# A change to a kernel

A Trainium2 kernel in Tile. Each change is traced through the code before it is run; then its result is given, and at the end why.

## The reference

~~~python
import numpy as np
import jax
import jax.numpy as jnp
def _softmax(x, axis=-1):
    return jax.nn.softmax(x, axis=axis)
def _gelu(x):
    return jax.nn.gelu(x, approximate=True)
def _silu(x):
    return jax.nn.silu(x)
def _sigmoid(x):
    return jax.nn.sigmoid(x)
def _layernorm(x, axis=-1, eps=1e-05):
    m = jnp.mean(x, axis=axis, keepdims=True)
    v = jnp.var(x, axis=axis, keepdims=True)
    return (x - m) / jnp.sqrt(v + eps)
def _scatter_add(tgt, idx, src, axis=0):
    return tgt.at[idx].add(src)
def _segment_sum(src, seg, n):
    return jax.ops.segment_sum(src, seg, n)
kernel_name = 'mk_xattn_seq_d1_seqx_r4_bc1146'
def setup_inputs(seed: int=0):
    np.random.seed(seed)
    _w = jnp.asarray
    def _rec_inputs():
        import jax
        import jax.numpy as jnp
        _rk = jax.random.key(seed)
        x = -0.0003929 + 0.9999 * jax.random.normal(jax.random.fold_in(_rk, 1), (32, 112, 512), jnp.float32)
        _lenS = 112 - jax.random.randint(jax.random.fold_in(_rk, 7), (32,), 0, max(1, 112 // 4) + 1, jnp.int32)
        _lenS2 = 375 - jax.random.randint(jax.random.fold_in(_rk, 8), (32,), 0, max(1, 375 // 4) + 1, jnp.int32)
        _ctx_2048P = jax.random.normal(jax.random.fold_in(_rk, 11), (32, 16, 512), jnp.float32)
        _ctx_2048c = jax.random.dirichlet(jax.random.fold_in(_rk, 511), 0.3 * jnp.ones((16,), jnp.float32), (32, 375))
        _ctx_2048t = jnp.einsum('bsk,bkd->bsd', _ctx_2048c, _ctx_2048P)
        _ctx_2048t = _ctx_2048t * jax.lax.rsqrt(jnp.mean(jnp.square(_ctx_2048t)) + 1e-12) * 0.953939
        ctx_2048 = -8.57375e-05 + 0.999917 * (_ctx_2048t + 0.3 * jax.random.normal(jax.random.fold_in(_rk, 611), (32, 375, 512), jnp.float32))
        _validS = jnp.arange(112)[None, :] < _lenS[:, None]
        _validS2 = jnp.arange(375)[None, :] < _lenS2[:, None]
        _causal = jnp.tril(jnp.ones((112, 112), dtype=bool))
        mask_BxS2_bf1 = jnp.ones((32, 375), dtype=bool)
        return (x, ctx_2048, mask_BxS2_bf1)
    x, ctx_2048, mask_BxS2_bf1 = _rec_inputs()
    def _L0_xattn_setup():
        import jax, jax.numpy as jnp
        import numpy as np
        HIDDEN = 512
        HEADS = 16
        HEAD_DIM = HIDDEN // HEADS
        LN_EPS = 1e-05
        GATE_INIT = 0.5
        def _layer_norm(x, gamma, beta):
            mu = jnp.mean(x, axis=-1, keepdims=True)
            var = jnp.mean(jnp.square(x - mu), axis=-1, keepdims=True)
            return (x - mu) * jax.lax.rsqrt(var + LN_EPS) * gamma + beta
        key = jax.random.key(seed)
        ks = jax.random.split(key, 8)
        B, T_TEXT, T_AUDIO = (4, 512, 375)
        s = 0.02
        return {'hidden_states': jax.random.normal(ks[0], (B, T_TEXT, HIDDEN), jnp.float32), 'audio_kv': jax.random.normal(ks[1], (B, T_AUDIO, HIDDEN), jnp.float32), 'audio_attention_mask': jnp.ones((B, T_AUDIO), dtype=bool), 'Wq': jax.random.normal(ks[2], (HIDDEN, HIDDEN), jnp.float32) * s, 'Wk': jax.random.normal(ks[3], (HIDDEN, HIDDEN), jnp.float32) * s, 'Wv': jax.random.normal(ks[4], (HIDDEN, HIDDEN), jnp.float32) * s, 'Wo': jax.random.normal(ks[5], (HIDDEN, HIDDEN), jnp.float32) * s, 'ln_gamma': jnp.ones((HIDDEN,), jnp.float32), 'ln_beta': jnp.zeros((HIDDEN,), jnp.float32), 'gate': jnp.array([GATE_INIT], jnp.float32)}
    _L0_xattn_all = _L0_xattn_setup()
    _L0_xattn_in = {k: v for k, v in _L0_xattn_all.items() if k in ('Wq', 'Wk', 'Wv', 'Wo', 'ln_gamma', 'ln_beta', 'gate')}
    del _L0_xattn_all
    return {'x': x, 'ctx_2048': ctx_2048, 'mask_BxS2_bf1': mask_BxS2_bf1, 'L0_xattn_Wq': _L0_xattn_in['Wq'], 'L0_xattn_Wk': _L0_xattn_in['Wk'], 'L0_xattn_Wv': _L0_xattn_in['Wv'], 'L0_xattn_Wo': _L0_xattn_in['Wo'], 'L0_xattn_ln_gamma': _L0_xattn_in['ln_gamma'], 'L0_xattn_ln_beta': _L0_xattn_in['ln_beta'], 'L0_xattn_gate': _L0_xattn_in['gate']}
def reference(x, ctx_2048, mask_BxS2_bf1, L0_xattn_Wq, L0_xattn_Wk, L0_xattn_Wv, L0_xattn_Wo, L0_xattn_ln_gamma, L0_xattn_ln_beta, L0_xattn_gate):
    import jax
    import jax.numpy as jnp
    def _L0_xattn_ref(hidden_states, audio_kv, audio_attention_mask, Wq, Wk, Wv, Wo, ln_gamma, ln_beta, gate):
        import jax, jax.numpy as jnp
        import numpy as np
        HIDDEN = 512
        HEADS = 16
        HEAD_DIM = HIDDEN // HEADS
        LN_EPS = 1e-05
        GATE_INIT = 0.5
        def _layer_norm(x, gamma, beta):
            mu = jnp.mean(x, axis=-1, keepdims=True)
            var = jnp.mean(jnp.square(x - mu), axis=-1, keepdims=True)
            return (x - mu) * jax.lax.rsqrt(var + LN_EPS) * gamma + beta
        B, Tt, D = hidden_states.shape
        Ta = audio_kv.shape[1]
        scale = HEAD_DIM ** (-0.5)
        a = _layer_norm(audio_kv, ln_gamma, ln_beta)
        Q = (hidden_states @ Wq.T).reshape(B, Tt, HEADS, HEAD_DIM).transpose(0, 2, 1, 3)
        K = (a @ Wk.T).reshape(B, Ta, HEADS, HEAD_DIM).transpose(0, 2, 1, 3)
        V = (a @ Wv.T).reshape(B, Ta, HEADS, HEAD_DIM).transpose(0, 2, 1, 3)
        scores = jnp.einsum('bhtd,bhsd->bhts', Q, K) * scale
        mask = audio_attention_mask[:, None, None, :]
        scores = jnp.where(mask, scores, jnp.float32(-jnp.inf))
        attn = jax.nn.softmax(scores, axis=-1)
        out = jnp.einsum('bhts,bhsd->bhtd', attn, V)
        out = out.transpose(0, 2, 1, 3).reshape(B, Tt, D)
        out = out @ Wo.T
        return hidden_states + jnp.tanh(gate) * out
    x = _L0_xattn_ref(x, ctx_2048, mask_BxS2_bf1, L0_xattn_Wq, L0_xattn_Wk, L0_xattn_Wv, L0_xattn_Wo, L0_xattn_ln_gamma, L0_xattn_ln_beta, L0_xattn_gate)
    return x
_drawn_inputs = setup_inputs
def setup_inputs(seed=0):
    import zlib
    import numpy as np
    out = dict(_drawn_inputs(seed))
    spreads = {'L0_xattn_ln_gamma': (1.0, 0.6), 'L0_xattn_ln_beta': (0.0, 0.8)}
    factors = {'L0_xattn_Wq': 8.0, 'L0_xattn_Wk': 8.0}
    for name, (base, spread) in spreads.items():
        noise = np.random.default_rng([zlib.crc32(name.encode()), seed]).standard_normal(out[name].shape)
        drawn = base * np.exp(spread * noise) if base else spread * noise
        out[name] = jnp.asarray(drawn.astype(out[name].dtype))
    for name, factor in factors.items():
        out[name] = (out[name] * factor).astype(out[name].dtype)
    return out
~~~

## The kernel

This version passes the check below.

~~~python
import math
from contextlib import ExitStack
import concourse.bass as bass
import concourse.tile as tile
from concourse import mybir
from concourse.masks import make_identity
from concourse._compat import with_exitstack
F32 = mybir.dt.float32
F32R = mybir.dt.float32r
F16 = mybir.dt.float16
U32 = mybir.dt.uint32
AF = mybir.ActivationFunctionType
ALU = mybir.AluOpType
AX = mybir.AxisListType
PSUM = bass.MemoryType.PSUM
G = 4
H = 16
HD = 32
KT = 4
NC3 = 3
CP = 125
CW = 126
NS = NC3 * CW
KP = NS + 2
VP = 2 * HD + 2
BIG = 32768.0
EXP_MASK = 0x7F800000
LOG_TOP = 12.0 * math.log(2.0)
EPS = 1e-5
@with_exitstack
def xattn_kernel(
    ctx: ExitStack,
    tc: tile.TileContext,
    x: bass.AP,
    cx: bass.AP,
    mask: bass.AP,
    wq: bass.AP,
    wk: bass.AP,
    wv: bass.AP,
    wo: bass.AP,
    gamma: bass.AP,
    beta: bass.AP,
    gate: bass.AP,
    out: bass.AP,
):
    nc = tc.nc
    B, NQ, D = x.shape
    NG = B // G
    GQ = G * NQ
    AW = GQ + 16
    ctx.enter_context(tc.manual_schedule())
    keep = ctx.enter_context(tc.tile_pool(name="keep", bufs=1))
    ps_pj = ctx.enter_context(tc.tile_pool(name="ps_pj", bufs=3, space=PSUM))
    ps_qk = ctx.enter_context(tc.tile_pool(name="ps_qk", bufs=2, space=PSUM))
    ps_mx = ctx.enter_context(tc.tile_pool(name="ps_mx", bufs=2, space=PSUM))
    ps_av = ctx.enter_context(tc.tile_pool(name="ps_av", bufs=1, space=PSUM))
    def kt(shape, dt, name):
        return keep.tile(shape, dt, name=name, tag=name)
    seq = [0]
    def nm(s):
        seq[0] += 1
        return f"{s}_{seq[0]}"
    def bank():
        return ps_pj.tile([128, 512], F32, name=nm("pj"), tag="pj")
    ident = kt([128, 128], F32, "ident")
    make_identity(nc, ident)
    wT = {}
    for w in "kvqo":
        wT[w] = (kt([128, KT, D], F32R, f"w{w}h"), kt([128, KT, D], F32R, f"w{w}l"))
    bk = kt([128, KT], F32, "bk")
    bv = kt([128, KT], F32, "bv")
    qmx = kt([128, 1], F32, "qmx")
    tg = kt([128, 1], F32, "tg")
    mbias = kt([128, NC3, B], F32, "mbias")
    mrow = kt([B, KP], F16, "mrow")
    kst = [kt([100, H, KP], F16, f"kst{i}") for i in range(2)]
    qst = [kt([100, H, NQ], F16, f"qst{i}") for i in range(3)]
    vct = [kt([128, NC3, H, VP], F16, f"vct{i}") for i in range(2)]
    aTh = kt([128, KT, NC3, CW], F32R, "aTh")
    aTl = kt([128, KT, NC3, CW], F32R, "aTl")
    khi = kt([128, KT, KP], F16, "khi")
    klo = kt([128, KT, KP], F16, "klo")
    NAT = 6
    ath = [kt([128, AW], F16, f"ath{i}") for i in range(NAT)]
    atl = [kt([128, AW], F16, f"atl{i}") for i in range(NAT)]
    x_pool = ctx.enter_context(tc.tile_pool(name="x_pool", bufs=1))
    cx_pool = ctx.enter_context(tc.tile_pool(name="cx_pool", bufs=2))
    def load_ctx(b):
        t = cx_pool.tile([128, NC3, D], F32, name=nm("cx"), tag="cx")
        src = cx[b].rearrange("(p c) f -> p c f", c=NC3)
        nc.sync.dma_start(out=t[0:112], in_=src[0:112])
        nc.sync.dma_start(out=t[112:CP], in_=src[112:CP])
        return t
    st = {}
    st["cx", 0] = load_ctx(0)
    with tc.tile_pool(name="prep", bufs=1) as prep:
        gb = prep.tile([128, D], F32, name="gb")
        bb = prep.tile([128, D], F32, name="bb")
        nat = {w: prep.tile([128, KT, D], F32, name=f"nat_{w}") for w in "kv"}
        nat["q"] = nat["k"]
        nat["o"] = nat["v"]
        tmp = prep.tile([128, KT, D], F32, name="wtmp")
        def load_perm(t, w):
            for j in range(4):
                nc.sync.dma_start(
                    out=t[32 * j : 32 * j + 32],
                    in_=w[128 * j : 128 * j + 128].rearrange("(m d) i -> d m i", d=HD),
                )
        def load_nat(t, w):
            nc.sync.dma_start(out=t, in_=w.rearrange("(m p) i -> p m i", p=128))
        load_perm(nat["k"], wk)
        nc.sync.dma_start(out=gb, in_=gamma.partition_broadcast(128))
        nc.sync.dma_start(out=bb, in_=beta.partition_broadcast(128))
        load_nat(nat["v"], wv)
        mk = prep.tile([B, CP * NC3], mybir.dt.uint8, name="mk")
        nc.sync.dma_start(out=mk, in_=mask)
        gt = prep.tile([128, 1], F32, name="gt")
        nc.sync.dma_start(out=gt, in_=gate.partition_broadcast(128))
        for t in kst:
            nc.gpsimd.memset(t[96:100], 1.0)
            nc.gpsimd.memset(t[96:98], BIG)
        for t in qst:
            nc.gpsimd.memset(t[96:100], BIG)
        for t in vct:
            nc.gpsimd.memset(t[:, :, :, HD : HD + 1], 1.0)
        nc.gpsimd.memset(aTh[:, :, :, CP:CW].bitcast(F32), 0.0)
        nc.gpsimd.memset(aTl[:, :, :, CP:CW].bitcast(F32), 0.0)
        nc.gpsimd.memset(khi[:, :, NS:KP], 0.0)
        nc.gpsimd.memset(klo[:, :, NS:KP], 0.0)
        for t in ath + atl:
            nc.gpsimd.memset(t[:, GQ:AW], 0.0)
        nc.scalar.activation(tg, gt, AF.Tanh)
        def scales(w, bias):
            mx = prep.tile([128, KT], F32, name=f"mx_{w}")
            ab = prep.tile([128, KT], F32, name=f"ab_{w}")
            p2 = prep.tile([128, KT], F32, name=f"p2_{w}")
            up = prep.tile([128, KT], F32, name=f"up_{w}")
            dn = prep.tile([128, KT], F32, name=f"dn_{w}")
            n = nat[w]
            nc.vector.tensor_tensor(tmp, n, bb.unsqueeze(1).broadcast_to([128, KT, D]), op=ALU.mult)
            nc.vector.tensor_reduce(out=bias, in_=tmp, axis=AX.X, op=ALU.add)
            nc.vector.tensor_tensor(n, n, gb.unsqueeze(1).broadcast_to([128, KT, D]), op=ALU.mult)
            nc.vector.tensor_reduce(out=mx, in_=n, axis=AX.X, op=ALU.max, apply_absolute_value=True)
            nc.vector.tensor_scalar(out=ab, in0=bias, scalar1=-1.0, scalar2=None, op0=ALU.mult)
            nc.vector.tensor_tensor(ab, ab, bias, op=ALU.max)
            nc.vector.scalar_tensor_tensor(out=mx, in0=mx, scalar=float(D), in1=ab, op0=ALU.mult, op1=ALU.add)
            nc.vector.tensor_scalar(out=mx, in0=mx, scalar1=1e-30, scalar2=None, op0=ALU.max)
            nc.vector.tensor_scalar(
                out=p2.bitcast(U32), in0=mx.bitcast(U32), scalar1=EXP_MASK, scalar2=None, op0=ALU.bitwise_and
            )
            nc.vector.reciprocal(up, p2)
            nc.vector.tensor_scalar(out=up, in0=up, scalar1=1024.0, scalar2=None, op0=ALU.mult)
            nc.vector.tensor_scalar(out=dn, in0=p2, scalar1=1.0 / 1024.0, scalar2=None, op0=ALU.mult)
            nc.vector.tensor_tensor(bias, bias, up, op=ALU.mult)
            for m in range(KT):
                nc.vector.tensor_scalar(out=n[:, m], in0=n[:, m], scalar1=up[:, m : m + 1], scalar2=None, op0=ALU.mult)
            return dn
        def transposed(w, rows=None):
            hi, lo = wT[w]
            for k in range(KT):
                p = bank()
                for m in range(KT):
                    nc.tensor.transpose(
                        p[:, 128 * m : 128 * m + 128], nat[w][:, m, 128 * k : 128 * k + 128], ident
                    )
                if rows is None:
                    nc.scalar.copy(hi[:, k], p)
                    nc.vector.tensor_tensor(lo[:, k], p, hi[:, k], op=ALU.subtract)
                else:
                    s = rows[:, k : k + 1]
                    nc.scalar.activation(hi[:, k], p, AF.Copy, scale=s)
                    nc.vector.scalar_tensor_tensor(
                        out=lo[:, k], in0=p, scalar=s, in1=hi[:, k], op0=ALU.mult, op1=ALU.subtract
                    )
        dk = scales("k", bk)
        transposed("k")
        load_perm(nat["q"], wq)
        dv = scales("v", bv)
        transposed("v")
        load_nat(nat["o"], wo)
        for m in range(KT):
            nc.vector.tensor_scalar(
                out=nat["q"][:, m], in0=nat["q"][:, m], scalar1=dk[:, m : m + 1], scalar2=None, op0=ALU.mult
            )
        transposed("q")
        def spread_max(dst, col):
            p = bank()
            n = col.shape[0]
            nc.tensor.matmul(p[:, :n], col.broadcast_to([n, 128]), ident[:n, :n], start=True, stop=True)
            nc.vector.tensor_reduce(out=dst, in_=p[:, :n], axis=AX.X, op=ALU.max)
        qm = prep.tile([128, 1], F32, name="qm")
        nc.vector.tensor_reduce(out=qm, in_=nat["q"], axis=AX.XY, op=ALU.max, apply_absolute_value=True)
        spread_max(qmx, qm)
        nc.vector.tensor_scalar(out=qmx, in0=qmx, scalar1=float(D), scalar2=None, op0=ALU.mult)
        mf = prep.tile([B, NC3, CW], F32, name="mf")
        nc.vector.memset(mf, 0.0)
        nc.vector.tensor_copy(mf[:, :, 0:CP], mk.rearrange("b (p c) -> b c p", c=NC3))
        nc.vector.memset(mrow, 0.0)
        nc.vector.tensor_scalar(
            out=mrow[:, 0:NS].rearrange("b (c p) -> b c p", c=NC3),
            in0=mf,
            scalar1=BIG,
            scalar2=-BIG,
            op0=ALU.mult,
            op1=ALU.add,
        )
        p = bank()
        for c in range(NC3):
            nc.tensor.transpose(p[:CW, c * B : c * B + B], mf[:, c], ident[:B, :B])
        nc.vector.tensor_scalar(
            out=mbias[:CW],
            in0=p[:CW, : NC3 * B].rearrange("p (c b) -> p c b", c=NC3),
            scalar1=1e30,
            scalar2=-1e30,
            op0=ALU.mult,
            op1=ALU.add,
        )
        nc.vector.tensor_scalar(out=mbias[:CW], in0=mbias[:CW], scalar1=LOG_TOP, scalar2=None, op0=ALU.add)
        transposed("o", rows=dv)
    q_pool = ctx.enter_context(tc.tile_pool(name="q_pool", bufs=2))
    xt_pool = ctx.enter_context(tc.tile_pool(name="xt_pool", bufs=1))
    w_pool = ctx.enter_context(tc.tile_pool(name="w_pool", bufs=2))
    e_pool = ctx.enter_context(tc.tile_pool(name="e_pool", bufs=2))
    o_pool = ctx.enter_context(tc.tile_pool(name="o_pool", bufs=1))
    def split3(p, lhs, rhs, n=None):
        pairs = ((0, 0), (0, 1), (1, 0))
        fns = []
        for i, (a, b) in enumerate(pairs):
            for k in range(KT):
                first, last = i == 0 and k == 0, i == 2 and k == KT - 1
                fns.append((lhs(a, k), rhs(b, k), first, last))
        for l, r, f, s in fns:
            nc.tensor.matmul(p, l, r, start=f, stop=s)
    def ln_stats(b):
        t = st["cx", b]
        s6 = w_pool.tile([128, NC3, 6], F32, name=nm("s6"), tag="s6")
        mv = w_pool.tile([128, NC3, 2], F32, name=nm("mv"), tag="mv")
        rs = w_pool.tile([128, NC3], F32, name=nm("rs"), tag="rs")
        ve = w_pool.tile([128, NC3], F32, name=nm("ve"), tag="ve")
        for c in range(NC3):
            nc.vector.bn_stats(out=s6[:CP, c], in_=t[:CP, c])
            nc.vector.bn_aggr(out=mv[:CP, c], in_=s6[:CP, c])
        nc.gpsimd.tensor_scalar(out=ve[:CP], in0=mv[:CP, :, 1], scalar1=EPS, scalar2=None, op0=ALU.add)
        nc.gpsimd.tensor_tensor(rs[:CP], ve[:CP], mhalf[:CP], op=ALU.pow)
        st["ln", b] = (mv, rs)
    def ln_apply(b):
        t = st["cx", b]
        mv, rs = st["ln", b]
        for c in range(NC3):
            nc.vector.tensor_scalar(
                out=t[:CP, c],
                in0=t[:CP, c],
                scalar1=mv[:CP, c, 0:1],
                scalar2=rs[:CP, c : c + 1],
                op0=ALU.subtract,
                op1=ALU.mult,
            )
    mhalf = kt([128, NC3], F32, "mhalf")
    nc.gpsimd.memset(mhalf, -0.5)
    def t_chunk(b, c):
        t = st["cx", b]
        p = bank()
        for k in range(KT):
            nc.tensor.transpose(p[:, 128 * k : 128 * k + CP], t[:CP, c, 128 * k : 128 * k + 128], ident[:CP, :CP])
        pv = p.rearrange("p (k s) -> p k s", k=KT)[:, :, 0:CP]
        nc.scalar.copy(aTh[:, :, c, 0:CP], pv)
        nc.vector.tensor_tensor(aTl[:, :, c, 0:CP], pv, aTh[:, :, c, 0:CP], op=ALU.subtract)
    def k_proj(b, m):
        p = bank()
        a = (aTh, aTl)
        split3(
            p[:, :NS],
            lambda i, k: wT["k"][i][:, k, 128 * m : 128 * m + 128],
            lambda i, k: a[i][:, k].rearrange("p c s -> p (c s)"),
        )
        nc.scalar.activation(khi[:, m, 0:NS], p[:, :NS], AF.Identity, bias=bk[:, m : m + 1])
        nc.vector.scalar_tensor_tensor(
            out=klo[:, m, 0:NS], in0=p[:, :NS], scalar=bk[:, m : m + 1], in1=khi[:, m, 0:NS], op0=ALU.add, op1=ALU.subtract
        )
    def k_stack(b):
        t = kst[b % 2]
        nc.sync.dma_start(out=t[96:97], in_=mrow[b : b + 1].unsqueeze(1).broadcast_to([1, H, KP]))
        for r, s in ((0, khi), (64, khi), (32, klo)):
            for j in range(4):
                nc.sync.dma_start(out=t[r : r + 32, 4 * j : 4 * j + 4], in_=s[32 * j : 32 * j + 32])
    def v_proj(b, c):
        p = bank()
        a = (aTh, aTl)
        split3(
            p[:CP],
            lambda i, k: a[i][:, k, c, 0:CP],
            lambda i, k: wT["v"][i][:, k],
        )
        v = vct[b % 2]
        pv = p[:CP].rearrange("p (h d) -> p h d", h=H)
        nc.scalar.copy(v[:CP, c, :, 0:HD], pv)
        nc.vector.tensor_tensor(v[:CP, c, :, HD + 1 : VP - 1], pv, v[:CP, c, :, 0:HD], op=ALU.subtract)
    def q_load(g):
        t = x_pool.tile([128, G, D], F32, name=nm("x"), tag="x")
        nc.sync.dma_start(out=t[:NQ], in_=x[G * g : G * g + G].rearrange("b q f -> q b f"))
        st["x", g] = t
    def q_scale(g):
        t = st["x", g]
        ax = w_pool.tile([128, 1], F32, name=nm("ax"), tag="ax")
        d = q_pool.tile([128, 1], F32, name=nm("d"), tag="d")
        sc = q_pool.tile([128, 1], F32, name=nm("sc"), tag="sc", bufs=3)
        nc.vector.tensor_reduce(out=ax[:NQ], in_=t[:NQ], axis=AX.XY, op=ALU.max, apply_absolute_value=True)
        spread_max(d, ax[:NQ])
        nc.vector.tensor_scalar(out=d, in0=d, scalar1=qmx, scalar2=1e-30, op0=ALU.mult, op1=ALU.max)
        nc.vector.tensor_scalar(
            out=sc.bitcast(U32), in0=d.bitcast(U32), scalar1=EXP_MASK, scalar2=None, op0=ALU.bitwise_and
        )
        nc.vector.reciprocal(d, sc)
        nc.vector.tensor_scalar(out=d, in0=d, scalar1=1024.0, scalar2=None, op0=ALU.mult)
        nc.vector.tensor_scalar(
            out=sc, in0=sc, scalar1=1.0 / (1024.0 * math.sqrt(HD)), scalar2=None, op0=ALU.mult
        )
        st["d", g] = d
        st["sc", g] = sc
        st["xT", g] = tuple(xt_pool.tile([128, KT, GQ], F32R, name=nm("xT"), tag=f"xT{i}") for i in range(2))
        st["q", g] = tuple(q_pool.tile([128, G, KT, NQ], F16, name=nm("q"), tag=f"q{i}") for i in range(2))
    def q_trans(g, k):
        t = st["x", g]
        hi, lo = st["xT", g]
        p = bank()
        for i in range(G):
            nc.tensor.transpose(
                p[:, NQ * i : NQ * i + NQ], t[:NQ, i, 128 * k : 128 * k + 128], ident[:NQ, :NQ]
            )
        nc.scalar.copy(hi[:, k], p[:, :GQ])
        nc.vector.tensor_tensor(lo[:, k], p[:, :GQ], hi[:, k], op=ALU.subtract)
    def q_proj(g, m):
        p = bank()
        xT = st["xT", g]
        split3(
            p[:, :GQ],
            lambda i, k: wT["q"][i][:, k, 128 * m : 128 * m + 128],
            lambda i, k: xT[i][:, k],
        )
        hi, lo = st["q", g]
        d = st["d", g]
        pv = p[:, :GQ].rearrange("p (b q) -> p b q", b=G)
        nc.scalar.activation(hi[:, :, m], pv, AF.Copy, scale=d)
        nc.vector.scalar_tensor_tensor(
            out=lo[:, :, m], in0=pv, scalar=d, in1=hi[:, :, m], op0=ALU.mult, op1=ALU.subtract
        )
    def q_stack(b):
        g, i = divmod(b, G)
        hi, lo = st["q", g]
        t = qst[b % 3]
        for r, s in ((0, hi), (32, hi), (64, lo)):
            for j in range(4):
                nc.sync.dma_start(out=t[r : r + 32, 4 * j : 4 * j + 4], in_=s[32 * j : 32 * j + 32, i])
    def max_head(b, h):
        if h == 0:
            st["M", b] = w_pool.tile([128, H], F32, name=nm("M"), tag="M")
        p = ps_mx.tile([128, 512], F32, name=nm("mx"), tag="mx")
        nc.tensor.matmul(p[:NQ, :NS], qst[b % 3][:97, h], kst[b % 2][:97, h, 0:NS], start=True, stop=True)
        nc.vector.tensor_reduce(out=st["M", b][:NQ, h : h + 1], in_=p[:NQ, :NS], axis=AX.X, op=ALU.max)
    def max_rows(b):
        p = bank()
        nc.tensor.transpose(p[:H, :NQ], st["M", b][:NQ], ident[:NQ, :NQ])
        mm = w_pool.tile([H, 2, NQ], F16, name=nm("mm"), tag="mm")
        nc.vector.tensor_scalar(out=mm[:, 0], in0=p[:H, :NQ], scalar1=-1.0 / BIG, scalar2=None, op0=ALU.mult)
        nc.vector.scalar_tensor_tensor(
            out=mm[:, 1], in0=mm[:, 0], scalar=-BIG, in1=p[:H, :NQ], op0=ALU.mult, op1=ALU.subtract
        )
        t = qst[b % 3]
        for r in range(2):
            nc.sync.dma_start(out=t[97 + r : 98 + r], in_=mm[:, r])
    def at_slot(b, g, c):
        return (3 * (4 * b + g) + c) % NAT
    def qk(b, g, c):
        p = ps_qk.tile([128, 512], F32, name=nm("qk"), tag="qk")
        k, q = kst[b % 2], qst[b % 3]
        for i in range(4):
            h = 4 * g + i
            nc.tensor.matmul(
                p[:, NQ * i : NQ * i + NQ], k[:99, h, CW * c : CW * c + 128], q[:99, h], start=True, stop=True
            )
        s = at_slot(b, g, c)
        e = e_pool.tile([128, GQ], F32, name=nm("e"), tag="e")
        sc = st["sc", b // G][:CP]
        bi = mbias[:CP, c, b : b + 1]
        nc.scalar.activation(e[:CP], p[:CP, :GQ], AF.Exp, bias=bi, scale=sc)
        nc.scalar.activation(ath[s][:CP, :GQ], p[:CP, :GQ], AF.Exp, bias=bi, scale=sc)
        nc.gpsimd.tensor_tensor(atl[s][:CP, :GQ], e[:CP], ath[s][:CP, :GQ], op=ALU.subtract)
    def av(b, g):
        if g == 0:
            st["o", b] = o_pool.tile([128, H, HD], F32, name=nm("o"), tag="o", bufs=2)
        p = ps_av.tile([128, 4, VP], F32, name=nm("av"), tag="av")
        v = vct[b % 2]
        for i in range(4):
            h = 4 * g + i
            for c in range(NC3):
                s = at_slot(b, g, c)
                nc.tensor.matmul(
                    p[:, i, 0 : VP - 1], ath[s][:CP, NQ * i : NQ * i + 128], v[:CP, c, h, 0 : VP - 1],
                    start=c == 0, stop=False, skip_group_check=True,
                )
            for c in range(NC3):
                s = at_slot(b, g, c)
                nc.tensor.matmul(
                    p[:, i, 0 : HD + 1], atl[s][:CP, NQ * i : NQ * i + 128], v[:CP, c, h, 0 : HD + 1],
                    start=False, stop=c == 2, skip_group_check=True,
                )
        t = w_pool.tile([128, 4, HD], F32, name=nm("t"), tag="t")
        u = w_pool.tile([128, 4, HD], F32, name=nm("u"), tag="u")
        r = w_pool.tile([128, 4, 1], F32, name=nm("r"), tag="r")
        nc.scalar.copy(t[:NQ], p[:NQ, :, HD + 1 : VP - 1])
        nc.vector.reciprocal(r[:NQ], p[:NQ, :, HD : HD + 1])
        nc.vector.tensor_tensor(u[:NQ], p[:NQ, :, 0:HD], t[:NQ], op=ALU.add)
        nc.vector.tensor_tensor(
            st["o", b][:NQ, 4 * g : 4 * g + 4], u[:NQ], r[:NQ].broadcast_to([NQ, 4, HD]), op=ALU.mult
        )
    def o_trans(b):
        xf = w_pool.tile([128, D], F32, name=nm("xf"), tag="xf")
        nc.sync.dma_start(out=xf[:NQ], in_=x[b])
        st["xf", b] = xf
        p = bank()
        o = st["o", b].rearrange("p h d -> p (h d)")
        for k in range(KT):
            nc.tensor.transpose(p[:, NQ * k : NQ * k + NQ], o[:NQ, 128 * k : 128 * k + 128], ident[:NQ, :NQ])
        oT = tuple(o_pool.tile([128, KT, NQ], F32R, name=nm("oT"), tag=f"oT{i}") for i in range(2))
        st["oT", b] = oT
        for k in range(KT):
            pk = p[:, NQ * k : NQ * k + NQ]
            nc.scalar.activation(oT[0][:, k], pk, AF.Identity, bias=bv[:, k : k + 1])
            nc.vector.scalar_tensor_tensor(
                out=oT[1][:, k], in0=pk, scalar=bv[:, k : k + 1], in1=oT[0][:, k], op0=ALU.add, op1=ALU.subtract
            )
    def o_proj(b):
        p = bank()
        oT = st["oT", b]
        split3(p[:NQ], lambda i, k: oT[i][:, k], lambda i, k: wT["o"][i][:, k])
        xf = st["xf", b]
        nc.vector.scalar_tensor_tensor(
            out=xf[:NQ], in0=p[:NQ], scalar=tg[:NQ], in1=xf[:NQ], op0=ALU.mult, op1=ALU.add
        )
        nc.sync.dma_start(out=out[b], in_=xf[:NQ])
    q_load(0)
    if B > 1:
        st["cx", 1] = load_ctx(1)
    ln_stats(0)
    ln_apply(0)
    for c in range(NC3):
        t_chunk(0, c)
    q_scale(0)
    for k in range(KT):
        q_trans(0, k)
    for m in range(KT):
        q_proj(0, m)
    if NG > 1:
        q_load(1)
    q_stack(0)
    for t in range(B + 2):
        units = []
        def put(pos, fn, *a):
            units.append((pos, len(units), fn, a))
        pos = 0.0
        if t < B:
            for m in range(KT):
                put(pos, k_proj, t, m)
                pos += 1.92
            put(pos - 0.01, k_stack, t)
            if t:
                put(1.0, q_stack, t)
            for c in range(NC3):
                put(pos, v_proj, t, c)
                pos += 2.6
                if t + 1 < B:
                    put(pos, t_chunk, t + 1, c)
                    pos += 0.45
            for h in range(H):
                put(11.0 + h * 0.68, max_head, t, h)
            put(22.4, max_rows, t)
            if t + 1 < B:
                put(0.5, ln_stats, t + 1)
                put(3.0, ln_apply, t + 1)
                pass
            if t + 2 < B:
                put(17.2, lambda b: st.__setitem__(("cx", b), load_ctx(b)), t + 2)
            g, r = divmod(t, G)
            g += 1
            if g < NG:
                if r == 0:
                    put(16.9, q_scale, g)
                    for k in range(KT):
                        put(17.0 + 0.01 * k, q_trans, g, k)
                if r == 1 and g + 1 < NG:
                    put(17.0, q_load, g + 1)
                put(20.3, q_proj, g, r)
        if 0 <= t - 2 < B:
            put(17.0, o_trans, t - 2)
            put(17.6, o_proj, t - 2)
        if 0 <= t - 1 < B:
            b = t - 1
            seqs = []
            for g in range(4):
                for c in range(NC3):
                    seqs.append((qk, b, g, c))
                    if g and c == 1:
                        seqs.append((av, b, g - 1))
            for i, s in enumerate(seqs):
                put(3.2 + i * (19.0 / len(seqs)), *s)
            put(22.3, av, b, 3)
        units.sort(key=lambda u: (u[0], u[1]))
        for _, _, fn, a in units:
            fn(*a)
_INS = (
    "x",
    "ctx_2048",
    "mask_BxS2_bf1",
    "L0_xattn_Wq",
    "L0_xattn_Wk",
    "L0_xattn_Wv",
    "L0_xattn_Wo",
    "L0_xattn_ln_gamma",
    "L0_xattn_ln_beta",
    "L0_xattn_gate",
)
def kernel(**inputs):
    import numpy as _np
    import concourse.bacc as _bacc
    from concourse.bass_utils import run_bass_kernel_spmd as _run
    nc = _bacc.Bacc("TRN2", target_bir_lowering=False, num_devices=1)
    arrays, args = {}, []
    for name in _INS:
        a = _np.ascontiguousarray(inputs[name])
        if a.dtype == _np.bool_:
            a = a.view(_np.uint8)
        arrays[f"in_{name}_dram"] = a
        args.append(nc.dram_tensor(f"in_{name}_dram", a.shape, mybir.dt.from_np(a.dtype), kind="ExternalInput").ap())
    shape = tuple(inputs["x"].shape)
    args.append(nc.dram_tensor("out_0_dram", shape, F32, kind="ExternalOutput").ap())
    with tile.TileContext(nc) as tc:
        xattn_kernel(tc, *args)
    r = _run(nc, [arrays], core_ids=[0])
    return r.results[0]["out_0_dram"]
~~~

## The check

Each version is built for the chip and then run in the instruction-level simulator with its race detector on. The run must end, and the outputs must be finite and agree with the reference within bounds. A version can fail by a data race, a semaphore race, a deadlock, NaN or inf, wrong values, a read of memory that it has not written, or a refusal by the build. The simulator fills memory that was never written with NaN and refuses most reads of bytes that still belong to an earlier tile. Tile gives a tile its slot at its first write; tiles of one tag take their slots in the order in which the code first writes them, while other ready work may be reordered; a deadlock over slots is found when the kernel is built. The race detector takes semaphore waits and drains, with what follows from them, as order. Queue order serves between TensorE's matmuls and transposes, except in the row-tile case below; on another engine it does not order a compute instruction's write after an earlier compute instruction's read, whatever the distance. It also counts as data races, when nothing orders them, two engines on one PSUM bank and 32-partition quadrant, reads included; two matmuls from different row tiles of one tiling mode into one bank and quadrant; and two Pool instructions in which different Q7 cores both read or both write the same 16 partitions, the cores being counted from each operand's start partition. A wait on an engine's compute instruction covers its earlier compute instructions. Most reads of SBUF or PSUM bytes last written under another tensor's name are refused, padding included.

## Change 1, to the kernel above

~~~diff
--- before.py
+++ after.py
@@ -92,7 +92,9 @@
         nc.sync.dma_start(out=t[112:CP], in_=src[112:CP])
         return t
     st = {}
-    st["cx", 0] = load_ctx(0)
+    def load_next(b):
+        st["cx", b] = load_ctx(b)
+    load_next(0)
     with tc.tile_pool(name="prep", bufs=1) as prep:
         gb = prep.tile([128, D], F32, name="gb")
         bb = prep.tile([128, D], F32, name="bb")
@@ -220,10 +222,10 @@
     q_pool = ctx.enter_context(tc.tile_pool(name="q_pool", bufs=2))
     xt_pool = ctx.enter_context(tc.tile_pool(name="xt_pool", bufs=1))
     w_pool = ctx.enter_context(tc.tile_pool(name="w_pool", bufs=2))
-    e_pool = ctx.enter_context(tc.tile_pool(name="e_pool", bufs=2))
+    e_pool = ctx.enter_context(tc.tile_pool(name="e_pool", bufs=3))
     o_pool = ctx.enter_context(tc.tile_pool(name="o_pool", bufs=1))
-    def split3(p, lhs, rhs, n=None):
-        pairs = ((0, 0), (0, 1), (1, 0))
+    def split3(p, lhs, rhs, data_left=True):
+        pairs = ((0, 0), (0, 1), (1, 0)) if data_left else ((0, 0), (1, 0), (0, 1))
         fns = []
         for i, (a, b) in enumerate(pairs):
             for k in range(KT):
@@ -272,6 +274,7 @@
             p[:, :NS],
             lambda i, k: wT["k"][i][:, k, 128 * m : 128 * m + 128],
             lambda i, k: a[i][:, k].rearrange("p c s -> p (c s)"),
+            data_left=False,
         )
         nc.scalar.activation(khi[:, m, 0:NS], p[:, :NS], AF.Identity, bias=bk[:, m : m + 1])
         nc.vector.scalar_tensor_tensor(
@@ -336,6 +339,7 @@
             p[:, :GQ],
             lambda i, k: wT["q"][i][:, k, 128 * m : 128 * m + 128],
             lambda i, k: xT[i][:, k],
+            data_left=False,
         )
         hi, lo = st["q", g]
         d = st["d", g]
@@ -387,7 +391,7 @@
         nc.gpsimd.tensor_tensor(atl[s][:CP, :GQ], e[:CP], ath[s][:CP, :GQ], op=ALU.subtract)
     def av(b, g):
         if g == 0:
-            st["o", b] = o_pool.tile([128, H, HD], F32, name=nm("o"), tag="o", bufs=2)
+            st["o", b] = o_pool.tile([128, H, HD], F32, name=nm("o"), tag="o")
         p = ps_av.tile([128, 4, VP], F32, name=nm("av"), tag="av")
         v = vct[b % 2]
         for i in range(4):
@@ -440,7 +444,7 @@
         nc.sync.dma_start(out=out[b], in_=xf[:NQ])
     q_load(0)
     if B > 1:
-        st["cx", 1] = load_ctx(1)
+        load_next(1)
     ln_stats(0)
     ln_apply(0)
     for c in range(NC3):
@@ -453,60 +457,53 @@
     if NG > 1:
         q_load(1)
     q_stack(0)
-    for t in range(B + 2):
-        units = []
-        def put(pos, fn, *a):
-            units.append((pos, len(units), fn, a))
-        pos = 0.0
-        if t < B:
-            for m in range(KT):
-                put(pos, k_proj, t, m)
-                pos += 1.92
-            put(pos - 0.01, k_stack, t)
-            if t:
-                put(1.0, q_stack, t)
+    units = []
+    def put(pos, fn, *a):
+        units.append((pos, len(units), fn, a))
+    L = 22.7
+    for t in range(B):
+        z = t * L
+        for m in range(KT):
+            put(z + 1.92 * m, k_proj, t, m)
+        put(z + 7.6, k_stack, t)
+        for c in range(NC3):
+            put(z + 7.7 + 3.05 * c, v_proj, t, c)
+            if t + 1 < B:
+                put(z + 10.3 + 3.05 * c, t_chunk, t + 1, c)
+        for h in range(H):
+            put(z + 16.2 + h * 1.05, max_head, t, h)
+        put(z + 16.2 + 16 * 1.05, max_rows, t)
+        if t:
+            put(z + 1.0, q_stack, t)
+        if t + 1 < B:
+            put(z + 2.0, ln_stats, t + 1)
+            put(z + 5.0, ln_apply, t + 1)
+        if t + 2 < B:
+            put(z + 17.2, load_next, t + 2)
+        g, r = divmod(t, G)
+        g += 1
+        if g < NG:
+            if r == 0:
+                put(z + 0.3, q_scale, g)
+                for k in range(KT):
+                    put(z + 1.93 + 1.92 * k, q_trans, g, k)
+            if r == 1 and g + 1 < NG:
+                put(z + 17.0, q_load, g + 1)
+            put(z + 20.3, q_proj, g, r)
+        put(z + 2 * L + 13.4, o_trans, t)
+        put(z + 2 * L + 17.0, o_proj, t)
+        seqs = []
+        for hg in range(4):
             for c in range(NC3):
-                put(pos, v_proj, t, c)
-                pos += 2.6
-                if t + 1 < B:
-                    put(pos, t_chunk, t + 1, c)
-                    pos += 0.45
-            for h in range(H):
-                put(11.0 + h * 0.68, max_head, t, h)
-            put(22.4, max_rows, t)
-            if t + 1 < B:
-                put(0.5, ln_stats, t + 1)
-                put(3.0, ln_apply, t + 1)
-                pass
-            if t + 2 < B:
-                put(17.2, lambda b: st.__setitem__(("cx", b), load_ctx(b)), t + 2)
-            g, r = divmod(t, G)
-            g += 1
-            if g < NG:
-                if r == 0:
-                    put(16.9, q_scale, g)
-                    for k in range(KT):
-                        put(17.0 + 0.01 * k, q_trans, g, k)
-                if r == 1 and g + 1 < NG:
-                    put(17.0, q_load, g + 1)
-                put(20.3, q_proj, g, r)
-        if 0 <= t - 2 < B:
-            put(17.0, o_trans, t - 2)
-            put(17.6, o_proj, t - 2)
-        if 0 <= t - 1 < B:
-            b = t - 1
-            seqs = []
-            for g in range(4):
-                for c in range(NC3):
-                    seqs.append((qk, b, g, c))
-                    if g and c == 1:
-                        seqs.append((av, b, g - 1))
-            for i, s in enumerate(seqs):
-                put(3.2 + i * (19.0 / len(seqs)), *s)
-            put(22.3, av, b, 3)
-        units.sort(key=lambda u: (u[0], u[1]))
-        for _, _, fn, a in units:
-            fn(*a)
+                seqs.append((qk, t, hg, c))
+                if hg and c == 1:
+                    seqs.append((av, t, hg - 1))
+        for i, s in enumerate(seqs):
+            put(z + L + 13.6 + i * (18.8 / len(seqs)), *s)
+        put(z + 2 * L + 11.0, av, t, 3)
+    units.sort(key=lambda u: (u[0], u[1]))
+    for _, _, fn, a in units:
+        fn(*a)
 _INS = (
     "x",
     "ctx_2048",
~~~

### Trace

1. The diff, in order.
- `load_next` wraps `load_ctx` and stores `st["cx", b]`.
- `e_pool` goes from 2 to 3 buffers of `[128, 448]` F32.
- `split3` gains `data_left`. `k_proj` and `q_proj` pass False, which touches the matmul order in a `pj` bank.
- Tag `o` goes from 2 buffers to 1.
- The prologue calls `load_next(1)`.
- The per-`t` sorted lists become one global list with L = 22.7. This touches the order of all accesses to `kst[2]`, `qst[3]`, `vct[2]`, `aTh/aTl`, `ath/atl[6]`, and the tags `M`, `mm`, `xf`, `x`, `xT`, `q`, `sc`.

2. `load_next`: at z+17.2 it loads cx(t+2) into the slot of cx(t). The last read of cx(t) is `t_chunk(t, 2)`, one block earlier at z-6.3. `ln_stats(t+1)` at z+2.0 needs cx(t+1), loaded at z-5.5 or in the prologue. These lines keep the order.

3. Space: `e` adds 448*4 = 1792 bytes per partition and `o` gives back 16*32*4 = 2048. The sum falls by 256 bytes, so no refusal comes from here.

4. `split3` with pairs (0,0),(1,0),(0,1): does a start flag land mid-group? `first` is still i==0 and k==0, and `last` is i==2 and k==3. Twelve matmuls run into one bank, with the same three products in another order. The group is intact.

5. `o` with one buffer: `av(t, 0)` is index 5 of the sequence, at z+36.3+5*1.2533 = z+42.57, and allocates `o`. `av(t, 3)` is at z+45.4+11.0 = z+56.4, and `o_trans(t)` reads at z+45.4+13.4 = z+58.8. The next allocation, `av(t+1, 0)`, is at z+65.27, after the reader. No cycle over the slot forms. `oT` is written at z+58.8, read by `o_proj` at z+62.4 and rewritten at z+81.5, so it is ordered.

6. `aTh/aTl`: `k_proj` ends at z+5.76. `v_proj(t, c)` runs at z+7.7, 10.75, 13.8 and `t_chunk(t+1, c)` at z+10.3, 13.35, 16.4. Each chunk is overwritten only after its reader. The next `k_proj` at z+22.7 finds all three chunks.

7. The q side: for g=1 (t=0), `q_scale` is at 0.3, `q_trans` at 1.93 to 7.69, and `q_proj(1, r)` at 20.3, 43.0, 65.7, 88.4. `q_stack(4)` is at 91.8, after the last. `q_load(2)` is at 39.7, after `q_trans(1, 3)`. `q_scale(2)` is at 91.1, after `q_proj(1, 3)`, so the single `xT` buffer is free. `q_stack(t+3)` is at z+69.1 and the last `qk(t)` at z+53.85, so the three `qst` tiles suffice. `sc` has 3 buffers, and group g-3 is finished well before `q_scale(g)`.

8. The max chain: `max_head(t, h)` runs z+16.2 to z+31.95, `max_rows(t)` is at z+33.0 and the first `qk(t)` at z+36.3. `M` and `mm` are each used within less than two blocks. Rows 97 and 98 of `qst[t%3]` are filled before `qk`.

9. `ath/atl`: `at_slot` gives slots 0..2 for even g and 3..5 for odd g. `av(t, 3)` at z+56.4 reads slots 3..5. `qk(t+1, 0, *)` starts at z+59.0 on slots 0..2, and `qk(t+1, 1, 0)` comes later. No slot is overwritten early.

10. `kst` has two tiles. Does `k_stack(t+2)` come after every reader of `kst[t % 2]`? The sequence has 15 entries: g=0 takes indices 0..2, g=1 3..6, g=2 7..10, g=3 has `qk` at 11 and 12, `av(t, 2)` at 13, and `qk(t, 3, 2)` at 14. The step is 18.8/15 = 1.2533. Index 14 lies at z+22.7+13.6+17.547 = z+53.847. `put(z + 7.6, k_stack, t)` for t+2 lies at z+45.4+7.6 = z+53.0. The writer is therefore emitted before the last reader. For t=0: `k_stack(2)` at 53.0, `qk(0, 3, 2)` at 53.847. For t=15: 393.5 against 394.347. For t=29, k_stack(31) at 711.3 against 712.147. For t=30 and t=31 no writer follows.

11. Can Tile or a semaphore repair this? `kst` tiles are allocated once, so no slot check sees a stale name. Dependencies follow code order, so the matmul is made to wait for the new DMAs. There is no race and no unwritten read: heads 12..15, chunk 2 of batch t, simply use the keys of batch t+2.

12. `vct[t % 2]`: `v_proj(t+2, 0)` is at z+53.1 and `v_proj(t+2, 1)` at z+56.15, both before `av(t, 3)` at z+56.4. Chunk 2 follows at z+59.2. So `av(t, 3)` multiplies chunks 0 and 1 by the values of batch t+2, a second fault of the same kind.

13. What does the wrong key block do to the exponential? Row 97/98 subtracts the row maximum of batch t, and `mbias` adds LOG_TOP = 12 ln 2. With correct keys the result is near 4096 at most. `ath` is F16 with ceiling 65504, so a foreign score above the old maximum by more than 4 ln 2 = 2.77 overflows it. Wq and Wk have deviation 0.16: q about 0.16*sqrt(512) = 3.6, k about 6 with gamma and beta spread, scaled score about 20. Over 30 batches, 4 heads and 112 queries, with 125 foreign keys against the maximum of 375, an excess over 2.77 is common.

14. There `ath` becomes inf, while `e` in F32 is mostly finite. `atl = e - ath` gives -inf, and the `av` sums mix inf and -inf into NaN. This rests on the F16 conversion giving inf; the Trainium skill does not say whether it saturates. If it saturated, finite wrong values would remain.

15. Weighing: space, slots, group flags and ordering show no fault. The early overwrite of `kst` is certain on every schedule, because it is in code order, and so is that of `vct`. The first trip already meets it. The F16 overflow makes non-finite values the likelier first sign, with plain wrong values next.

Verdict before the run: it produces NaN or inf (chance of passing: 3 in 100).

### Result

The version produced NaN or inf.

~~~text
NonfiniteError: ath5_107 has 1628 nonfinite elements, 2.907142857142857%
~~~

## Trying a fix

Steps 10 and 13 found this fault. `ath5` is slot 5, chunk 2 of groups 1 and 3, and so the target of `qk(t, 3, 2)`. The 1628 elements are 2.907 percent of 125*448 = 56000, that write's region. Step 12's early `vct` overwrite needs mending too.

~~~diff
--- before.py
+++ after.py
@@ -500,6 +500,6 @@
                     seqs.append((av, t, hg - 1))
         for i, s in enumerate(seqs):
-            put(z + L + 13.6 + i * (18.8 / len(seqs)), *s)
-        put(z + 2 * L + 11.0, av, t, 3)
+            put(z + L + 10.6 + i * (18.8 / len(seqs)), *s)
+        put(z + 2 * L + 7.0, av, t, 3)
     units.sort(key=lambda u: (u[0], u[1]))
     for _, _, fn, a in units:
~~~

The first `qk(t)` moves to z+33.3, after `max_rows(t)` at z+33.0. The last lies at z+50.85, before `k_stack(t+2)` at z+53.0, and `av(t, 3)` at z+52.4, before `v_proj(t+2, 0)` at z+53.1. The single `o` buffer is reused at z+62.27, after `o_trans(t)` at z+58.8. Slots 3..5 are still read before `qk(t+1, 1, 0)`, and space is unchanged. A second hidden fault is the remaining, small risk. Chance of passing: 92 in 100.

The patched version passed the check.

The run confirms that the two moved positions together end in a pass; neither moved line ran alone, and the patched version was not run on a chip. The patch cures both early overwrites by code order and keeps the merged list, the 3 `e` buffers and the single `o` buffer. It gives up distance: `qk(t, 0, 0)` follows `max_rows(t)` by 0.3 positions instead of 3.3, so less work is listed between them.

## Why change 1 failed

The rule comes from the code: `kst` and `vct` have two tiles each. The last `qk` of batch b must therefore be emitted before `k_stack(b+2)`, and `av(b, 3)` before `v_proj(b+2, 0)`. Before the change, separate sorted lists per `t` finished batch b's `qk` and `av` in block b+1, and the writers for b+2 came in block b+2.

A chip would be harmed too: the program itself orders the wrong keys first.

The trace in hindsight. The forecast before the run was right. Step 10 decided it, with `k_stack` at z+53.0 against the last `qk` at z+53.847; steps 13 and 14 carried it to the F16 overflow. The positions of steps 10 and 12, the 2.77 threshold and the slot map hold when recounted.

Whether the F16 conversion gives inf or saturates was left open in step 14. The failing run settles for the simulator only that `ath` became nonfinite; it stops there, before any NaN in `av` needs to be considered. The size of the scores in step 13 was an estimate, and the nonfinite elements agree with it. The `vct` fault of step 12 is not shown by the message. The patched version removes both faults at once, so its pass does not show what the second would have done alone.

To carry over. When per-iteration schedules are merged into one list sorted by position, compute for each hand-rotated buffer the position of its last reader and of the writer one rotation later. Tile keeps the code's order of conflicting accesses and will not restore the intended one.
